# A change to a kernel

A Trainium2 kernel in raw Bass. Each change is traced through the code before it is run; then its result is given, and at the end why.

## The inputs

From the reference program:

~~~python
kernel_name = 'mk_vit_tower_d1_tok_img768_r4_ab8a28'
~~~

The reference program's inputs, by name, type and shape:

~~~text
x: float32 [64, 3, 128, 128]
L0_tok_patch_w: float32 [192, 3, 16, 16]
L0_tok_patch_b: float32 [192]
L0_tok_ln_g: float32 [192]
L0_tok_ln_b: float32 [192]
L0_tok_qkv_w: float32 [192, 576]
L0_tok_qkv_b: float32 [576]
L0_tok_proj_w: float32 [192, 192]
L0_tok_proj_b: float32 [192]
L0_tok_ff1_w: float32 [192, 768]
L0_tok_ff1_b: float32 [768]
L0_tok_ff2_w: float32 [768, 192]
L0_tok_ff2_b: float32 [192]
L0_attn_in_proj_weight: float32 [576, 192]
L0_attn_in_proj_bias: float32 [576]
L0_attn_logit_scale: float32 [12, 1, 1]
L0_attn_head_scale: float32 [12, 1, 1]
L0_attn_out_w: float32 [192, 192]
L0_attn_out_b: float32 [192]
L0_ffn_wq: float32 [192, 192]
L0_ffn_bq: float32 [192]
L0_ffn_wk: float32 [192, 192]
L0_ffn_bk: float32 [192]
L0_ffn_wv: float32 [192, 192]
L0_ffn_bv: float32 [192]
L0_ffn_wo: float32 [192, 192]
L0_ffn_bo: float32 [192]
L0_ffn_ln1_g: float32 [192]
L0_ffn_ln1_b: float32 [192]
L0_ffn_ln2_g: float32 [192]
L0_ffn_ln2_b: float32 [192]
L0_ffn_fc1_w: float32 [768, 192]
L0_ffn_fc1_b: float32 [768]
L0_ffn_fc2_w: float32 [192, 768]
L0_ffn_fc2_b: float32 [192]
L0_ffn_r_ln_g: float32 [192]
L0_ffn_r_ln_b: float32 [192]
L0_ffn_r_in_w: float32 [128, 192]
L0_ffn_r_in_b: float32 [128]
L0_ffn_r_o1_w: float32 [128, 256]
L0_ffn_r_o1_b: float32 [128]
L0_ffn_r_o2_w: float32 [64, 128]
L0_ffn_r_o2_b: float32 [64]
L0_ffn_r_o3_w: float32 [4, 64]
L0_ffn_r_o3_b: float32 [4]
L0_ffn_lra_down: float32 [3, 64, 192]
L0_ffn_lra_up: float32 [3, 192, 64]
~~~

## The kernel

This version passes the check below. Parts that the changes do not touch are left out, as marked.

~~~python
from contextlib import ExitStack
import numpy as np
# ... lines 3 to 8 stand in the diff
AX = mybir.AxisListType.X
IMAGES, SEQ, DIM, HEADS, MLP = 64, 64, 192, 12, 768
PATCH, CHANNELS = 16, 3
FEATS = CHANNELS * PATCH * PATCH
P = 128
HALF = DIM // 2
HD = DIM // HEADS
HH = HEADS // 2
TOKENS = IMAGES * SEQ
GROUP = 512
TILES = GROUP // P
GROUPS = TOKENS // GROUP
KP = FEATS // P
KM = MLP // P
PART = 256
PARTS = TOKENS // PART
UNITS = 2 * TOKENS // P
UPP = 2 * PART // P
UPG = 8
RHD, RH2, BITS = 128, 64, 2
RANK3 = 192
ROW = DIM + 8
# ... lines 31 to 36 stand in the diff
        body(i, lambda lag, i=i: 0 <= i - lag < turns)
    with engine.Fori(lags + 1, turns) as i:
        body(i, lambda lag: True)
    for i in range(turns, turns + lags):
        body(i, lambda lag, i=i: 0 <= i - lag < turns)
def sweep_pairs(engine, turns, lags, body):
# ... lines 43 to 49 left out
def wait(engine, sem, value):
    if isinstance(value, int) and value <= 0:
        return
    engine.wait_ge(sem, value)
def waits(engine, *pairs):
    values = [v for _, v in pairs]
    for v in values:
        if not isinstance(v, int):
            engine.compute_val(v)
    for (sem, _), value in zip(pairs, values):
        wait(engine, sem, value)
class Memory:
    def __init__(self, nc, ctx, phase):
        self.nc, self.ctx, self.phase, self.held = nc, ctx, phase, []
        ctx.callback(self.clear)
# ... lines 65 to 72 stand in the diff
        self.held.append(self.nc.alloc_semaphore(f"{self.phase}_{name}"))
        return self.held[-1]
    def sems(self, name, n):
        return [self.sem(f"{name}{i}") for i in range(n)]
def load_weights(nc, mem, w, ins):
    done = {k: mem.sem(f"loaded_{k}") for k in ("patch", "ff", "tok", "cos", "ffn")}
    counts = dict.fromkeys(done, 0)
    plan = {k: [] for k in done}
    def take(which, dst, src):
        plan[which].append((dst, src))
        counts[which] += 16
    def chunked(which, name, key, rows, chunks, cols, bias=None):
        w[name] = mem.sb(name, [rows + (bias is not None), chunks, cols])
# ... lines 86 to 91 left out
    def spread(which, name, key, cols):
        w[name] = mem.sb(name, [P, cols])
        take(which, w[name][:, :], ins[key].rearrange("(a n) -> a n", a=1).to_broadcast([P, cols]))
    def plain(which, name, key, rows, cols):
        w[name] = mem.sb(name, [rows, cols])
# ... lines 97 to 103 left out
    chunked("ff", "ff1", "tok_ff1_w", HALF, 2, MLP, "tok_ff1_b")
    chunked("ff", "ff2", "tok_ff2_w", P, KM, DIM)
    column("ff", "ff2_col", "tok_ff2_b", HALF, 2)
    spread("ff", "ff2_b", "tok_ff2_b", DIM)
# ... lines 108 to 114 left out
    chunked("ffn", "r_in_raw", "r_in_w", HALF, 2, RHD)
    chunked("ffn", "ffn_qkv_raw", "ffn_qkv_w", HALF, 2, 3 * DIM)
    chunked("ffn", "fc1_raw", "fc1_w", HALF, 2, MLP)
# ... lines 118 to 120 left out
    chunked("ffn", "r_o1", "r_o1_w", RHD, 2, RHD)
    column("ffn", "r_o1_b", "ffn_r_o1_b", RHD, 1)
    plain("ffn", "r_o2", "r_o2_w", RHD, RH2)
# ... lines 124 to 131 left out
    w["fold_bias"] = mem.sb("fold_bias", [1, RHD + 3 * DIM + MLP])
    for at, key, n in ((0, "ffn_r_in_b", RHD), (RHD, "ffn_qkv_b", 3 * DIM), (RHD + 3 * DIM, "ffn_fc1_b", MLP)):
        take("ffn", w["fold_bias"][0:1, at:at + n], ins[key].rearrange("(a n) -> a n", a=1))
    w["done"], w["counts"], w["plan"] = done, counts, plan
def start_loads(engine, w, which):
    for dst, src in w["plan"][which]:
        engine.dma_start(dst, src).then_inc(w["done"][which], 16)
def layer(pe, out, lhs, rhs):
# ... lines 140 to 145 stand in the diff
    return slice(n * size, (n + 1) * size)
def patch_phase(nc, w, patches, x1_dram, y_dram):
    with ExitStack() as ctx:
        mem = Memory(nc, ctx, "patch")
        raw = mem.sb("raw", [P, 2, KP, GROUP])
        xr = mem.sb("xr", [P, TILES, DIM])
        stats = mem.sb("stats", [P, TILES, 6])
        mv = mem.sb("mv", [P, TILES, 2])
        vare = mem.sb("vare", [P, TILES])
        power = mem.sb("power", [P, TILES])
        rstd = mem.sb("rstd", [P, TILES])
        posb = mem.sb("posb", [P, DIM])
# ... lines 158 to 164 stand in the diff
        ps_t = [mem.ps(f"ps_t{i}") for i in range(2)]
        ps_h = [mem.ps(f"ps_h{i}") for i in range(2)]
        ps_y = [mem.ps(f"ps_y{i}") for i in range(2)]
        raw_loaded = mem.sems("raw_loaded", 2)
        const_set = mem.sem("const_set")
        posb_set = mem.sem("posb_set")
        patched = mem.sem("patched")
        evacuated = mem.sem("evacuated")
        counted = mem.sem("counted")
        measured = mem.sem("measured")
        varied = mem.sem("varied")
        rooted = mem.sem("rooted")
        normed = mem.sem("normed")
# ... lines 178 to 183 stand in the diff
        y_summed = mem.sem("y_summed")
        y_ready = mem.sem("y_ready")
        x1_stored = mem.sem("x1_stored")
        y_stored = mem.sem("y_stored")
        with nc.Block() as block:
            @block.sync
            def _(sp):
                start_loads(sp, w, "patch")
                sp.dma_start(raw[:, 0, :, :], patches[0]).then_inc(raw_loaded[0], 16)
                start_loads(sp, w, "ff")
                def turn(i, par, active):
                    if active(0) and not (isinstance(i, int) and i == 0):
                        wait(sp, patched, TILES * (i - 1))
                        sp.dma_start(raw[:, par, :, :], patches[i]).then_inc(raw_loaded[par], 16)
                    if isinstance(i, int) and i == 1:
# ... lines 199 to 207 left out
            def _(pe):
                pe.wait_ge(w["done"]["patch"], w["counts"]["patch"])
                pe.wait_ge(const_set, 2)
                def turn(i, par, active):
                    if active(1):
                        wait(pe, placed, TILES * i)
                        for c in range(2):
                            wait(pe, xt_ready, 2 * (i - 2) + c + 1 if not (isinstance(i, int) and i < 2) else 0)
                            for t in range(TILES):
                                last = pe.transpose(ps_t[c][0:HALF, span(t, P)], x1[:, t, span(c, HALF)], w["ident"][:, :])
                            last.then_inc(turned, 1)
                    if active(0):
                        wait(pe, raw_loaded[par], 16 * (i // 2 + 1) if isinstance(i, int) else 8 * (i - par) + 16)
                        for t in range(TILES):
                            wait(pe, evacuated, TILES * i + t - 1)
                            layer(pe, ps_patch[t % 2][:, 0:DIM],
                                  [raw[:, par, k, span(t, P)] for k in range(KP)],
# ... lines 225 to 235 stand in the diff
                                if m == 0:
                                    wait(pe, gelued, KM * (i - 1) + k + 1)
                                last = pe.matmul(ps_y[m][0:HALF, :], w["ff2"][:, k, span(m, HALF)], hT[:, k, :],
                                                 start=(k == 0), stop=(k == KM - 1))
                            last.then_inc(y_summed, 1)
                sweep_pairs(pe, GROUPS, 1, turn)
            @block.scalar
            def _(act):
                act.wait_ge(w["done"]["ff"], w["counts"]["ff"])
                def turn(i, par, active):
                    if active(1):
                        for k in range(KM):
                            wait(act, hidden, KM * (i - 1) + k + 1)
                            act.activation(hT[:, k, :], ps_h[k % 2][:, :], ACT.Gelu_apprx_tanh).then_inc(gelued, 1)
# ... lines 250 to 255 left out
                        for a in range(2):
                            act.dma_start(y_dram[2 * (i - 1) + a], yT[:, :, span(a, PART)]).then_inc(y_stored, 16)
                sweep_pairs(act, GROUPS, 1, turn)
            @block.gpsimd
            def _(pool):
                pool.memset(power[:, :], -0.5).then_inc(const_set, 1)
                pool.wait_ge(w["done"]["patch"], w["counts"]["patch"])
                pool.tensor_tensor(posb[:, :], w["ln_b"][:, :], w["pe"][:, :], ALU.add).then_inc(posb_set, 1)
                pool.wait_ge(const_set, 2)
# ... lines 265 to 272 left out
                        wait(pool, x1_stored, 16 * i)
                        wait(pool, turned, 2 * i)
                        for t in range(TILES):
                            wait(pool, gained, TILES * i + t + 1)
                            pool.tensor_tensor(x1[:, t, :], xg[:, t, :], posb[:, :], ALU.add).then_inc(placed, 1)
# ... lines 278 to 291 stand in the diff
                            dve.tensor_tensor(xr[:, t, :], ps_patch[t % 2][:, 0:DIM], w["patch_b"][:, :], ALU.add).then_inc(evacuated, 1)
                            wait(dve, evacuated, TILES * i + t + 1)
                            dve.bn_stats(stats[:, t, :], xr[:, t, :]).then_inc(counted, 1)
                            dve.drain()
                            dve.bn_aggr(mv[:, t, :], stats[:, t, :]).then_inc(measured, 1)
                        wait(dve, measured, TILES * i + TILES)
                        dve.tensor_scalar(vare[:, :], mv[:, :, 1], EPS, None, ALU.add).then_inc(varied, 1)
                        wait(dve, rooted, i + 1)
                        wait(dve, gained, TILES * i)
# ... lines 301 to 306 stand in the diff
    qkv_w = w[{"tok": "tok_qkv", "cos": "cos_qkv", "ffn": "ffn_qkv"}[kind]]
    proj_w = w[{"tok": "tok_proj", "cos": "cos_proj", "ffn": "ffn_proj"}[kind]]
    loaded = w["done"][kind], w["counts"][kind]
    L_S, L_V, L_VCOPY = (9, 6, 8) if cos else (4, 5, 5)
    L_SUM, L_T, L_PV = L_S + 1, L_S + 3, L_S + 4
    L_PROJ = L_PV + 1
# ... lines 313 to 316 left out
    with ExitStack() as ctx:
        mem = Memory(nc, ctx, kind)
        xT = mem.sb("xT", [HALF + 1, 2, 2, PART])
# ... lines 320 to 356 left out
        const_set = mem.sem("const_set")
# ... lines 358 to 406 left out
        with nc.Block() as block:
            @block.sync
            def _(sp):
                def load(j, par):
                    wait(sp, v_mm, j - 1)
                    sp.dma_start(xT[0:HALF, par, :, :], x_src(j)).then_inc(x_loaded[par], 16)
# ... lines 413 to 419 left out
                sp.wait_ge(const_set, 5)
                def step(i, u, active):
                    lag, at = (7, 0) if cos else (0, 1)
                    j, par, _, r = part(i, u, lag)
                    if active(lag) and r == at:
                        waits(sp, (qk_ready if cos else k_ready, 2 * j + 2 if cos else j + 1), (scored, UPP * (j - 1)))
                        for h in range(HH):
                            rows = span(h, HD)
                            sp.dma_start(kmask[rows, par, :, h, :], qkT[rows, par, 2:4, :]).then_inc(kmask_loaded[par], 16)
                    if not cos:
                        j, par, _, r = part(i, u, L_PROJ + 1)
                        if active(L_PROJ + 1) and r == UPP - 1:
                            wait(sp, out_ready, 2 * (j + 1))
                            sp.dma_start(out_dram[j], outb[:, par, :, :]).then_inc(stored[par], 16)
                            if not (isinstance(j, int) and j + 2 >= PARTS):
                                load_res(j + 2, par)
                    j, par, _, r = part(i, u, L_V)
                    if active(L_V) and r == 0 and not (isinstance(j, int) and j + 2 >= PARTS):
# ... lines 438 to 443 left out
            def _(pe):
                pe.wait_ge(*loaded)
                pe.wait_ge(const_set, 5)
                def project_part(out, cols, par, into):
                    for m in range(2):
                        c0 = cols + m * HALF
                        last = layer(pe, out[0:HALF, span(m, PART)],
                                     [qkv_w[0:HALF, 0, c0:c0 + HALF], qkv_w[0:HALF + 1, 1, c0:c0 + HALF]],
                                     [xT[0:HALF, par, 0, :], xT[0:HALF + 1, par, 1, :]])
                    last.then_inc(into, 1)
                def step(i, u, active):
                    if active(L_S):
# ... lines 456 to 461 left out
                        for a in range(2):
                            cols = slice(t * P + a * SEQ, t * P + (a + 1) * SEQ)
                            last = pe.matmul(ps_s[ring][span(a, SEQ), 0:HH * SEQ], qkT[:, par, c, cols],
                                             kmask[:, par, c, :, cols], start=True, stop=True)
                        last.then_inc(scored, 1)
                    if active(L_T):
# ... lines 468 to 470 left out
                        for b in range(3):
                            last = pe.transpose(ps_pt[ring][:, span(b, P)],
                                                probs[:, (u - L_T) % 4, 2 * b:2 * b + 2, :].rearrange("p h k -> p (h k)"),
                                                w["ident"][:, :])
                        last.then_inc(turned, 1)
                    j, par, before, r = part(i, u, L_N)
                    if cos and active(L_N) and r == 0:
                        for t in range(2):
                            wait(pe, qkn_ready, 2 * j + t + 1)
                            wait(pe, qk_copied, 2 * min(j + 1, PARTS - 1) + t + 1 if isinstance(j, int) else 2 * (j + 1) + t + 1)
                            for m in range(4):
                                last = pe.transpose(ps_x[t][0:HALF, span(m, P)], qkn[:, t, span(m, HALF)], w["ident"][:, :])
                            last.then_inc(qkt, 1)
# ... lines 484 to 492 left out
                    if active(L_V) and r == 0:
                        if cos:
                            wait(pe, v_ready, j)
                        else:
                            wait(pe, k_ready, min(j + 2, PARTS) if isinstance(j, int) else j + 2)
                        for a in range(4):
                            for odd in range(2):
                                c0 = V0 + odd * HALF
                                last = layer(pe, ps_v[span(odd, SEQ), span(a, HALF)],
                                             [xT[0:HALF, par, 0, span(a, SEQ)], xT[0:HALF + 1, par, 1, span(a, SEQ)]],
                                             [qkv_w[0:HALF, 0, c0:c0 + HALF], qkv_w[0:HALF + 1, 1, c0:c0 + HALF]])
                        last.then_inc(v_mm, 1)
                    if active(L_PV):
# ... lines 506 to 512 left out
                        for a in range(2):
                            for b in range(3):
                                last = pe.matmul(ps_o[span(b, 2 * HD), c * P + a * SEQ:c * P + (a + 1) * SEQ],
                                                 vblk[:, par, 2 * t + a, 3 * c + b, :], probsT[:, ring, b, span(a, SEQ)],
                                                 start=True, stop=True)
                        last.then_inc(mixed, 1)
                    j, par, before, r = part(i, u, 0)
                    if active(0) and cos and r == 0:
                        wait(pe, x_loaded[par], 16 * (before + 1))
                        for t in range(2):
                            wait(pe, qk_ready, 2 * (j - 2) + t + 1 if not (isinstance(j, int) and j < 2) else 0)
                            wait(pe, qk_copied, 2 * (j - 1) + t + 1 if not (isinstance(j, int) and j < 1) else 0)
                            layer(pe, ps_x[t][:, 0:2 * DIM], [xT[0:HALF, par, 0, span(t, P)], xT[0:HALF + 1, par, 1, span(t, P)]],
                                  [qkv_w[0:HALF, 0, 0:2 * DIM], qkv_w[0:HALF + 1, 1, 0:2 * DIM]]).then_inc(qk_mm, 1)
                    if not cos and active(L_PROJ):
                        j, par, before, r = part(i, u, L_PROJ)
                        if r % 2:
# ... lines 530 to 532 left out
                            layer(pe, ps_r[:, 0:DIM], [oT[0:HALF, t, 0, :], oT[0:HALF + 1, t, 1, :]],
# ... lines 534 to 536 left out
            def _(act):
# ... lines 538 to 540 left out
                def step(i, u, active):
# ... lines 542 to 552 left out
                    if active(0) and cos and r == 1:
                        for t in range(2):
                            wait(act, qk_mm, 2 * j + t + 1)
                            wait(act, norm_summed, 2 * (j - 1) + t + 1 if not (isinstance(j, int) and j == 0) else 0)
                            act.activation(square[:, t, :], ps_x[t][:, 0:2 * DIM], ACT.Square).then_inc(squared, 1)
                            wait(act, qkn_ready, 2 * (j - 1) + t + 1 if not (isinstance(j, int) and j == 0) else 0)
# ... lines 559 to 578 left out
                    if cos and active(L_N) and r == 0:
                        for t in range(2):
# ... lines 581 to 584 left out
                            act.activation(qkT[0:HALF, par, :, span(t, P)],
                                           ps_x[t][0:HALF, :].rearrange("p (c t) -> p c t", c=4), ACT.Copy).then_inc(qk_ready, 1)
                    j, par, before, r = part(i, u, L_VCOPY)
                    if active(L_VCOPY) and r == 0:
                        wait(act, v_mm, j + 1)
                        wait(act, mixed, UPP * (j - 1))
                        for odd in range(2):
                            last = act.activation(vblk[span(odd, SEQ), par, :, :, span(odd, HD)],
                                                   ps_v[span(odd, SEQ), 0:4 * HALF].rearrange("p (a b d) -> p a b d", a=4, d=HD),
                                                  ACT.Copy)
                        last.then_inc(v_ready, 1)
                run(act, step)
            @block.gpsimd
            def _(pool):
                pool.memset(kmask[:, 0, :, :, :], 0.0).then_inc(const_set, 1)
                pool.memset(kmask[:, 1, :, :, :], 0.0).then_inc(const_set, 1)
# ... lines 601 to 626 left out
            def _(dve):
                dve.memset(xT[HALF:HALF + 1, :, :, :], 1.0).then_inc(const_set, 1)
                dve.memset(qkT[HALF:P, :, :, :], 0.0).then_inc(const_set, 1)
                if not cos:
                    dve.memset(oT[HALF:HALF + 1, :, :, :], 1.0)
                dve.memset(vblk[:, :, :, :, :], 0.0).then_inc(const_set, 1)
# ... lines 633 to 638 left out
                dve.wait_ge(const_set, 5)
                def step(i, u, active):
# ... lines 641 to 652 left out
                    if active(L_S):
# ... lines 654 to 659 left out
                        dve.tensor_tensor(shifted[:, ring, :, :], scores,
                                          rowmax[:, ring, :].unsqueeze(2).to_broadcast([P, HH, SEQ]), ALU.subtract).then_inc(shift_done, 1)
# ... lines 662 to 669 left out
                    if cos and active(0) and r == 1:
# ... lines 671 to 679 left out
                        dve.tensor_scalar(rnorm[:, :, :].bitcast(I32), floor2[:, :, :].bitcast(I32), -0.5, float(RSQRT_BITS),
                                          ALU.mult, ALU.add).then_inc(guessed, 1)
                    j, par, before, r = part(i, u, 4)
                    if cos and active(4) and r == 0:
# ... lines 684 to 695 left out
                        for t in range(2):
                            wait(dve, qk_copied, 2 * j + t + 1)
                            wait(dve, qkt, 2 * (j - 1) + t + 1 if not (isinstance(j, int) and j == 0) else 0)
# ... lines 699 to 705 left out
                        wait(dve, kmask_loaded[par], 16 * HH * before)
                        dve.tensor_copy(qkT[0:HALF, par, 2:4, :],
                                        ps_x[0][0:HALF, :].rearrange("p (c t) -> p c t", c=2)).then_inc(k_ready, 1)
                run(dve, step)
def mlp_phase(nc, w, x2_dram, h_dram, big):
    with ExitStack() as ctx:
# ... lines 712 to 718 stand in the diff
        mv = mem.sb("mv", [P, TILES, 2])
        vare = mem.sb("vare", [P, TILES])
        power = mem.sb("power", [P, TILES])
        rstd = mem.sb("rstd", [P, TILES])
        un = mem.sb("un", [P, TILES, DIM])
        ps_t = [mem.ps(f"ps_t{i}") for i in range(2)]
        ps_u = [mem.ps(f"ps_u{i}") for i in range(2)]
        ps_h = [mem.ps(f"ps_h{i}") for i in range(2)]
        ps_f = [mem.ps(f"ps_f{i}") for i in range(2)]
        const_set = mem.sem("const_set")
# ... lines 729 to 734 stand in the diff
        summed = mem.sem("summed")
        added = mem.sem("added")
        counted, measured = mem.sem("counted"), mem.sem("measured")
        varied, rooted = mem.sem("varied"), mem.sem("rooted")
        normed = mem.sem("normed")
        u_turned = mem.sem("u_turned")
        u_ready = mem.sem("u_ready")
        h_stored = mem.sem("h_stored")
        with nc.Block() as block:
            @block.sync
            def _(sp):
# ... lines 746 to 754 left out
            @block.tensor
            def _(pe):
                pe.wait_ge(const_set, 2)
                def turn(i, active):
                    if active(1):
# ... lines 760 to 767 stand in the diff
                            wait(pe, u_ready, 2 * (i - 3) + c + 1 if not (isinstance(i, int) and i < 3) else 0)
                            for t in range(TILES):
                                last = pe.transpose(ps_u[c][0:HALF, span(t, P)], un[:, t, span(c, HALF)], w["ident"][:, :])
                            last.then_inc(u_turned, 1)
                    if active(0):
                        wait(pe, x2_loaded, 16 * (i + 1))
                        for c in range(2):
                            wait(pe, xt_ready, 2 * (i - 1) + c + 1 if not (isinstance(i, int) and i < 1) else 0)
                            for t in range(TILES):
                                last = pe.transpose(ps_t[c][0:HALF, span(t, P)], x2[:, t, span(c, HALF)], w["ident"][:, :])
                            last.then_inc(turned, 1)
                    if active(1):
                        wait(pe, gelued, KM * i)
                        for t in range(TILES):
                            wait(pe, added, TILES * (i - 1) + t - 1)
                            layer(pe, ps_f[t % 2][:, 0:DIM], [hT[:, k, span(t, P)] for k in range(KM)],
# ... lines 784 to 786 left out
            def _(act):
                def turn(i, active):
                    if active(1):
                        for k in range(KM):
                            wait(act, hidden, KM * (i - 1) + k + 1)
                            wait(act, summed, TILES * (i - 1))
                            act.activation(hT[:, k, :], ps_h[k % 2][:, :], ACT.Gelu_apprx_tanh).then_inc(gelued, 1)
# ... lines 794 to 801 left out
            def _(pool):
                pool.memset(power[:, :], -0.5).then_inc(const_set, 1)
                pool.wait_ge(const_set, 2)
# ... lines 805 to 807 left out
                        wait(pool, added, TILES * (i - 1))
                        pool.tensor_tensor(x2b[:, :, :], x2[:, :, :],
                                           w["ff2_b"][:, :].unsqueeze(1).to_broadcast([P, TILES, DIM]), ALU.add).then_inc(biased, 1)
                        wait(pool, varied, i)
                        pool.tensor_tensor(rstd[:, :], vare[:, :], power[:, :], ALU.pow).then_inc(rooted, 1)
# ... lines 813 to 825 stand in the diff
                        for t in range(TILES):
                            n = TILES * (i - 1) + t + 1
                            wait(dve, summed, n)
                            dve.tensor_tensor(h[:, t, :], ps_f[t % 2][:, 0:DIM], x2b[:, t, :], ALU.add).then_inc(added, 1)
                            wait(dve, added, n)
# ... lines 831 to 837 left out
                        for t in range(TILES):
                            last = dve.tensor_scalar(un[:, t, :], h[:, t, :], mv[:, t, 0:1], rstd[:, t:t + 1],
                                                     ALU.subtract, ALU.mult)
                        last.then_inc(normed, 1)
                sweep(dve, GROUPS, 2, turn)
def fold_phase(nc, w):
    jobs = (("r_in", "r_ln", RHD, 0), ("ffn_qkv", "ln1", 3 * DIM, RHD), ("fc1", "ln2", MLP, RHD + 3 * DIM))
    pieces = [(name, norm, a, min(a + 512, n), at) for name, norm, n, at in jobs for a in range(0, n, 512)]
    with ExitStack() as ctx:
        mem = Memory(nc, ctx, "fold")
        bias_row = mem.sb("bias_row", [1, RHD + 3 * DIM + MLP])
# ... lines 849 to 853 left out
        with nc.Block() as block:
            @block.tensor
            def _(pe):
                pe.wait_ge(w["done"]["ffn"], w["counts"]["ffn"])
                for (name, norm, a, b, at), bank in zip(pieces, banks):
                    raw = w[name + "_raw"]
                    layer(pe, bank[0:1, 0:b - a], [w[norm + "_b"][:, c:c + 1] for c in range(2)],
                          [raw[:, c, a:b] for c in range(2)]).then_inc(shifted, 1)
            @block.vector
            def _(dve):
                dve.wait_ge(w["done"]["ffn"], w["counts"]["ffn"])
                dve.wait_ge(w["done"]["cos"], w["counts"]["cos"])
# ... lines 866 to 872 left out
                for n, (name, norm, a, b, at) in enumerate(pieces):
# ... lines 874 to 878 left out
            def _(sp):
# ... lines 880 to 883 left out
def router_phase(nc, w, big, h_dram, h4_dram, z_dram, bits_dram, zn_dram):
    with ExitStack() as ctx:
        mem = Memory(nc, ctx, "router")
        oT = mem.sb("oT", [HALF + 1, 2, GROUP])
# ... lines 888 to 900 left out
        znT = mem.sb("znT", [HALF + 1, 2, GROUP])
        eT = mem.sb("eT", [P, GROUP])
        esum = mem.sb("esum", [P, 8])
        emean = mem.sb("emean", [P, 8])
        h1 = mem.sb("h1", [P, GROUP])
        h2 = mem.sb("h2", [RH2 + 1, GROUP])
# ... lines 907 to 911 left out
        ps_t = [mem.ps(f"ps_t{i}") for i in range(2)]
        ps_e, ps_1, ps_2, ps_l = (mem.ps(f"ps_{x}") for x in "e12l")
        const_set = mem.sem("const_set")
# ... lines 915 to 935 left out
        with nc.Block() as block:
            @block.sync
            def _(sp):
                def turn(i, active):
# ... lines 940 to 947 left out
                    if active(2):
                        wait(sp, znt_ready, 2 * (i - 1))
                        for a in range(2):
                            sp.dma_start(zn_dram[2 * (i - 2) + a], znT[0:HALF, :, span(a, PART)]).then_inc(zn_stored, 16)
# ... lines 952 to 960 left out
            def _(pe):
                pe.wait_ge(const_set, 5)
                def turn(i, active):
                    if active(3):
                        wait(pe, mean_ready, i - 2)
                        wait(pe, h1_ready, i - 3)
                        layer(pe, ps_1[:, :].rearrange("p (b n) -> p b n", n=SEQ), [w["r_o1"][:, 0, :], w["r_o1"][:, 1, :]],
                              [eT[:, :].rearrange("p (b n) -> p b n", n=SEQ),
                               emean[:, :].unsqueeze(2).to_broadcast([P, 8, SEQ])]).then_inc(h1_mm, 1)
                    if active(1):
                        wait(pe, o_ready, 2 * i)
                        for t in range(TILES):
                            wait(pe, added, TILES * (i - 1) + t - 1)
                            layer(pe, ps_a[t % 2][:, 0:DIM], halves(oT, span(t, P)),
# ... lines 975 to 979 left out
                    if active(2):
                        wait(pe, zn_ready, i - 1)
                        for c in range(2):
                            wait(pe, znt_ready, 2 * (i - 3) + c + 1 if not (isinstance(i, int) and i < 3) else 0)
                            for t in range(TILES):
                                last = pe.transpose(ps_t[c][0:HALF, span(t, P)], zn[:, t, span(c, HALF)], w["ident"][:, :])
                            last.then_inc(turned, 1)
                    if active(3):
                        wait(pe, h2_ready, i - 2)
                        wait(pe, route_step, RS * (i - 3))
                        for t in range(TILES):
                            last = pe.matmul(ps_l[:, span(t, 2 * BITS)], h2[:, span(t, P)], w["r_o3"][:, :], start=True, stop=True)
                        last.then_inc(l_mm, 1)
                    if active(2):
                        wait(pe, znt_ready, 2 * (i - 1))
                        wait(pe, e_ready, i - 2)
                        layer(pe, ps_e[:, :], [w["r_in"][0:HALF, 0, :], w["r_in"][0:HALF + 1, 1, :]],
                              halves(znT, slice(0, GROUP))).then_inc(e_mm, 1)
                sweep(pe, GROUPS, 3, turn)
            @block.scalar
            def _(act):
                def turn(i, active):
# ... lines 1002 to 1015 left out
                    if active(2):
                        for c in range(2):
# ... lines 1018 to 1020 left out
                            act.activation(znT[0:HALF, c, :], ps_t[c][0:HALF, :], ACT.Copy).then_inc(znt_ready, 1)
# ... lines 1022 to 1026 left out
            def _(pool):
                pool.memset(power[:, :], -0.5).then_inc(const_set, 1)
                pool.wait_ge(const_set, 5)
# ... lines 1030 to 1037 left out
            def _(dve):
                dve.memset(oT[HALF:HALF + 1, :, :], 1.0).then_inc(const_set, 1)
                dve.memset(znT[HALF:HALF + 1, :, :], 1.0).then_inc(const_set, 1)
                dve.memset(h2[RH2:RH2 + 1, :], 1.0).then_inc(const_set, 1)
                dve.memset(route[:, :, :], 0.0).then_inc(const_set, 1)
                dve.wait_ge(const_set, 5)
                def turn(i, active):
                    if active(1):
# ... lines 1046 to 1064 left out
                        for t in range(TILES):
                            dve.tensor_scalar(z[:, t, :], h4[:, t, :], mv[:, t, 0:1], rstd[:, t:t + 1],
                                              ALU.subtract, ALU.mult).then_inc(z_ready, 1)
# ... lines 1068 to 1070 left out
                        for t in range(TILES):
                            last = dve.tensor_scalar(zn[:, t, :], z[:, t, :], rz[:, t:t + 1], None, ALU.mult)
                        last.then_inc(zn_ready, 1)
                    if active(3):
# ... lines 1075 to 1079 left out
                        pairs = logits[:, :, :].rearrange("p t (b l) -> p t b l", l=2)
                        dve.tensor_tensor(beat[:, :, :], pairs[:, :, :, 1], pairs[:, :, :, 0], ALU.is_gt).then_inc(route_step, 1)
# ... lines 1082 to 1086 left out
                        dve.tensor_tensor(route[:, :, 3], route[:, :, 1], both[:, :], ALU.subtract).then_inc(route_step, 1)
                        dve.tensor_tensor(route[:, :, 4], route[:, :, 0], both[:, :], ALU.subtract).then_inc(route_step, 1)
                        dve.scalar_tensor_tensor(beat[:, :, 0], route[:, :, 0], -1.0, route[:, :, 1], ALU.mult, ALU.subtract).then_inc(select_step, 1)
# ... lines 1090 to 1101 left out
def last_phase(nc, w, h5_dram, bits_dram, h4_dram, out_dram):
    with ExitStack() as ctx:
        mem = Memory(nc, ctx, "last")
        h5 = mem.sb("h5", [P, TILES, DIM])
        h5r = mem.sb("h5r", [P, TILES, DIM])
        bits = mem.sb("bits", [P, TILES, 8])
        h4 = mem.sb("h4", [P, TILES, DIM])
        select = mem.sb("select", [P, TILES, 8])
        stats = mem.sb("stats", [P, TILES, 6])
        mv = mem.sb("mv", [P, TILES, 2])
        vare = mem.sb("vare", [P, TILES])
# ... lines 1113 to 1119 stand in the diff
        outT = mem.sb("outT", [HALF, 2, GROUP])
        down = mem.sb("down", [P, TILES, RANK3])
        downT = mem.sb("downT", [HALF, 2, GROUP])
        base = mem.sb("base", [P, TILES, DIM])
        fin = mem.sb("fin", [P, TILES, DIM])
        ps_t = [mem.ps(f"ps_t{i}") for i in range(2)]
        ps_h = [mem.ps(f"ps_h{i}") for i in range(2)]
        ps_f = [mem.ps(f"ps_f{i}") for i in range(2)]
        ps_d = [mem.ps(f"ps_d{i}") for i in range(2)]
        const_set = mem.sem("const_set")
        h5_loaded, r_loaded, s_loaded = mem.sem("h5_loaded"), mem.sem("r_loaded"), mem.sem("s_loaded")
        counted, measured = mem.sem("counted"), mem.sem("measured")
# ... lines 1132 to 1137 stand in the diff
        biased = mem.sem("biased")
        out_ready = mem.sem("out_ready")
        o_turned, ot_ready = mem.sem("o_turned"), mem.sem("ot_ready")
        downed, down_ready = mem.sem("downed"), mem.sem("down_ready")
        d_turned, dt_ready = mem.sem("d_turned"), mem.sem("dt_ready")
        upped = mem.sem("upped")
# ... lines 1144 to 1146 left out
        with nc.Block() as block:
            @block.sync
            def _(sp):
# ... lines 1150 to 1167 left out
            def _(pe):
                pe.wait_ge(const_set, 2)
                def transposes(source, into, rows=HALF):
                    for c in range(2):
                        for t in range(TILES):
                            last = pe.transpose(ps_t[c][0:rows, span(t, P)], source[:, t, span(c, HALF)], w["ident"][:, :])
                        last.then_inc(into, 1)
                def second(i, t):
                    wait(pe, biased, TILES * (i - 2) + t - 1)
                    layer(pe, ps_f[t % 2][:, 0:DIM], [hT[:, k, span(t, P)] for k in range(KM)],
# ... lines 1178 to 1188 stand in the diff
                        wait(pe, xt_ready, 2 * (i - 1) if not isinstance(i, int) else 2 * min(i - 1, GROUPS))
                        transposes(out, o_turned)
                    if active(1):
                        wait(pe, normed, i)
                        wait(pe, ot_ready, 2 * (i - 2))
                        if isinstance(i, int):
                            wait(pe, dt_ready, 2 * (i - 3))
                        transposes(xn, turned)
                    if active(3):
                        wait(pe, ot_ready, 2 * (i - 2))
                        for t in range(TILES):
# ... lines 1200 to 1204 left out
                            layer(pe, ps_d[t % 2][:, 0:RANK3], [outT[:, c, span(t, P)] for c in range(2)],
# ... lines 1206 to 1210 left out
                    if active(3):
                        wait(pe, down_ready, TILES * (i - 2))
                        wait(pe, xt_ready, 2 * i if not isinstance(i, int) else 2 * min(i, GROUPS))
# ... lines 1214 to 1217 left out
                    if active(3):
                        wait(pe, dt_ready, 2 * (i - 2))
                        for t in range(TILES):
                            if t >= 2:
                                wait(pe, fin_ready, TILES * (i - 3) + t - 1)
                            layer(pe, ps_d[t % 2][:, 0:DIM], [downT[:, c, span(t, P)] for c in range(2)],
# ... lines 1224 to 1226 left out
            def _(act):
                def turn(i, active):
                    if active(2):
                        for k in range(KM):
                            wait(act, hidden, KM * (i - 2) + k + 1)
                            wait(act, summed, TILES * (i - 2))
                            act.activation(hT[:, k, :], ps_h[k % 2][:, :], ACT.Gelu).then_inc(gelued, 1)
                    if active(3):
                        for c in range(2):
                            wait(act, o_turned, 2 * (i - 3) + c + 1)
                            wait(act, downed, TILES * (i - 3))
                            act.activation(outT[:, c, :], ps_t[c][0:HALF, :], ACT.Copy).then_inc(ot_ready, 1)
                        for c in range(2):
                            wait(act, d_turned, 2 * (i - 3) + c + 1)
                            wait(act, upped, TILES * (i - 3))
                            act.activation(downT[:, c, :], ps_t[c][0:HALF, :], ACT.Copy).then_inc(dt_ready, 1)
                sweep(act, GROUPS, 3, turn)
            @block.gpsimd
            def _(pool):
                pool.memset(power[:, :], -0.5).then_inc(const_set, 1)
                pool.wait_ge(const_set, 2)
# ... lines 1248 to 1251 left out
                    if active(3):
                        wait(pool, s_loaded, 32 * (i - 2))
                        wait(pool, out_ready, TILES * (i - 2))
                        wait(pool, fin_ready, TILES * (i - 3))
                        pool.tensor_tensor(base[:, :, :], h4[:, :, :], out[:, :, :], ALU.add).then_inc(based, 1)
# ... lines 1257 to 1263 stand in the diff
                        for t in range(TILES):
                            n = TILES * (i - 1) + t + 1
                            dve.bn_stats(stats[:, t, :], h5[:, t, :]).then_inc(counted, 1)
                            dve.drain()
                            dve.bn_aggr(mv[:, t, :], stats[:, t, :]).then_inc(measured, 1)
# ... lines 1269 to 1271 left out
                        wait(dve, turned, 2 * (i - 1))
                        for t in range(TILES):
                            last = dve.tensor_scalar(xn[:, t, :], h5[:, t, :], mv[:, t, 0:1], rstd[:, t:t + 1],
                                                     ALU.subtract, ALU.mult)
                        last.then_inc(normed, 1)
# ... lines 1277 to 1283 stand in the diff
                            wait(dve, downed, TILES * (i - 3) + t + 1)
                            if t == 0:
                                wait(dve, d_turned, 2 * (i - 3))
                            dve.tensor_tensor(down[:, t, :].rearrange("p (k r) -> p k r", k=3),
                                              ps_d[t % 2][:, 0:RANK3].rearrange("p (k r) -> p k r", k=3),
# ... lines 1289 to 1311 left out
def vit_tower(nc, ins, out, scratch):
    tiles4 = lambda x: x.rearrange("(g t) p f -> g p t f", t=TILES)
    tiles2 = lambda x: x.rearrange("(g t) p f -> g p t f", t=2)
    s = scratch
    with ExitStack() as ctx:
# ... lines 1317 to 1324 stand in the diff
            mlp_phase(nc, w, tiles4(s["x2"]), tiles4(s["h"]), big)
            attention_phase(nc, w, "cos", lambda j: big[0:HALF, :, bass.ds(PART * j, PART)], None, None, big)
            fold_phase(nc, w)
            router_phase(nc, w, big, tiles4(s["h"]), tiles4(s["h4"]), tiles4(s["zb"])[:, :, :, 0:DIM],
                         tiles4(s["zb"])[:, :, :, DIM:ROW], s["zn"])
# ... lines 1330 to 1334 left out
COLUMNS = {"tok_ff2_b": HALF, "head_scale": HALF, "ffn_r_o1_b": RHD, "ffn_r_o2_b": RH2, **dict.fromkeys(NORMS, HALF)}
UNSPREAD = [k for k in COLUMNS if k != "tok_ff2_b"]
def positions():
    pos = np.arange(SEQ, dtype=np.float32)[:, None]
    i = np.arange(DIM // 2, dtype=np.float32)[None, :]
# ... lines 1340 to 1343 left out
def lay_out(inputs):
    x = {k.replace("L0_", ""): np.asarray(v) for k, v in inputs.items()}
    side = x["x"].shape[2] // PATCH
    tokens = x["x"].reshape(IMAGES, CHANNELS, side, PATCH, side, PATCH).transpose(1, 3, 5, 0, 2, 4).reshape(KP, P, GROUPS, GROUP)
    def qkv(wt):
        v = wt[..., 2 * DIM:].reshape(*wt.shape[:-1], HEADS // 2, 2, HD)
        v = np.swapaxes(v, -3, -2).reshape(*wt.shape[:-1], DIM)
        return np.concatenate([wt[..., :2 * DIM], v], axis=-1)
    a = {
# ... lines 1353 to 1355 left out
        "ident": np.eye(P, dtype=np.float32),
# ... lines 1357 to 1379 left out
def kernel(**inputs):
# ... lines 1381 to 1384 left out
    ins = {k: nc.dram_tensor(f"in_{k}", v.shape, mybir.dt.from_np(v.dtype), kind="ExternalInput").ap() for k, v in arrays.items()}
    out = nc.dram_tensor("out", (TOKENS // P, P, DIM), F32, kind="ExternalOutput").ap()
    scratch = {k: nc.dram_tensor(f"scratch_{k}", shape, F32, kind="Internal").ap() for k, shape in SCRATCH.items()}
# ... lines 1388 to 1390 left out
~~~

## The check

Each version is built for the chip and then run in the instruction-level simulator with its race detector on. The run must end, and the outputs must be finite and agree with the reference within bounds. A version can fail by a data race, a semaphore race, a deadlock, NaN or inf, wrong values, a read of memory that it has not written, or a refusal by the build. The simulator fills memory that was never written with NaN and refuses most reads of bytes that still belong to an earlier tile. The race detector takes semaphore waits and drains, with what follows from them, as order. Queue order serves between TensorE's matmuls and transposes, except in the row-tile case below; on another engine it does not order a compute instruction's write after an earlier compute instruction's read, whatever the distance. It also counts as data races, when nothing orders them, two engines on one PSUM bank and 32-partition quadrant, reads included; two matmuls from different row tiles of one tiling mode into one bank and quadrant; and two Pool instructions in which different Q7 cores both read or both write the same 16 partitions, the cores being counted from each operand's start partition. A wait on an engine's compute instruction covers its earlier compute instructions. Most reads of SBUF or PSUM bytes last written under another tensor's name are refused, padding included.

## Change 1, to the kernel above

~~~diff
--- before.py
+++ after.py
@@ -3,6 +3,7 @@
 import concourse.bass as bass
 from concourse import mybir
 F32 = mybir.dt.float32
+F32R = mybir.dt.float32r
 I32 = mybir.dt.int32
 ALU = mybir.AluOpType
 ACT = mybir.ActivationFunctionType
@@ -31,6 +32,7 @@
 EPS = 1e-5
 LOGIT_SCALE_MAX = float(np.log(100.0))
 NORM_MIN2 = 1e-24
+HIGH_BITS = -(1 << 12)
 RSQRT_BITS = 0x5F3759DF
 def sweep(engine, turns, lags, body):
     for i in range(lags + 1):
@@ -65,8 +67,8 @@
     def clear(self):
         self.nc.clear_and_free_semaphores(self.held)
         self.nc.all_engine_barrier()
-    def sb(self, name, shape):
-        return self.ctx.enter_context(self.nc.sbuf_tensor(f"{self.phase}_{name}", shape, F32))
+    def sb(self, name, shape, dtype=F32):
+        return self.ctx.enter_context(self.nc.sbuf_tensor(f"{self.phase}_{name}", shape, dtype))
     def ps(self, name, shape=(P, 512)):
         return self.ctx.enter_context(self.nc.psum_tensor(f"{self.phase}_{name}", list(shape), F32))
     def sem(self, name):
@@ -140,6 +142,20 @@
     for n, (a, b) in enumerate(zip(lhs, rhs)):
         last = pe.matmul(out, a, b, start=(n == 0), stop=(n == len(lhs) - 1))
     return last
+def split_layer(pe, out, lhs, rhs):
+    pairs = [(a[m], b[n]) for a, b in zip(lhs, rhs) for m, n in ((0, 0), (0, 1), (1, 0))]
+    for n, (a, b) in enumerate(pairs):
+        last = pe.matmul(out, a, b, start=(n == 0), stop=(n == len(pairs) - 1))
+    return last
+def split(dve, x, masked, high, low, steps, n):
+    dve.tensor_scalar(masked.bitcast(I32), x.bitcast(I32), HIGH_BITS, None, ALU.bitwise_and).then_inc(steps, 1)
+    wait(dve, steps, n + 1)
+    dve.tensor_copy(high, masked).then_inc(steps, 1)
+    return dve.tensor_tensor(low, x, masked, ALU.subtract)
+def split_chunk(high, low, k):
+    return [(high[0:HALF + c, c, span(k, P)], low[0:HALF + c, c, span(k, P)]) for c in range(2)]
+def split_halves(x):
+    return [(x[0:HALF + c, 0, c, :], x[0:HALF + c, 1, c, :]) for c in range(2)]
 def halves(x, cols):
     return [x[0:HALF, 0, cols], x[0:HALF + 1, 1, cols]]
 def span(n, size):
@@ -158,7 +174,8 @@
         xn = mem.sb("xn", [P, TILES, DIM])
         xg = mem.sb("xg", [P, TILES, DIM])
         x1 = mem.sb("x1", [P, TILES, DIM])
-        xT = mem.sb("xT", [HALF + 1, 2, GROUP])
+        xm = mem.sb("xm", [HALF, GROUP])
+        xT = mem.sb("xT", [HALF + 1, 2, 2, GROUP], F32R)
         hT = mem.sb("hT", [P, KM, GROUP])
         yT = mem.sb("yT", [HALF, 2, GROUP])
         ps_patch = [mem.ps(f"ps_patch{i}") for i in range(2)]
@@ -178,6 +195,9 @@
         gained = mem.sem("gained")
         placed = mem.sem("placed")
         turned = mem.sem("turned")
+        weight_step = mem.sem("weight_step")
+        weight_split = mem.sem("weight_split")
+        xt_step = mem.sem("xt_step")
         xt_ready = mem.sem("xt_ready")
         hidden = mem.sem("hidden")
         gelued = mem.sem("gelued")
@@ -225,11 +245,11 @@
                                   [w["patch_w"][:, k, :] for k in range(KP)]).then_inc(patched, 1)
                     if active(1):
                         wait(pe, w["done"]["ff"], w["counts"]["ff"])
+                        wait(pe, weight_split, 1)
                         wait(pe, xt_ready, 2 * i)
                         for k in range(KM):
                             wait(pe, gelued, KM * (i - 1) + k - 1)
-                            layer(pe, ps_h[k % 2][:, :], [w["ff1"][0:HALF, 0, span(k, P)], w["ff1"][0:HALF + 1, 1, span(k, P)]],
-                                  halves(xT, slice(0, GROUP))).then_inc(hidden, 1)
+                            split_layer(pe, ps_h[k % 2][:, :], split_chunk(w["ff1_high"], w["ff1_low"], k), split_halves(xT)).then_inc(hidden, 1)
                         for m in range(2):
                             wait(pe, y_ready, 2 * (i - 1) + m - 1)
                             for k in range(KM):
@@ -278,14 +298,16 @@
                 sweep_pairs(pool, GROUPS, 1, turn)
             @block.vector
             def _(dve):
-                dve.memset(xT[HALF:HALF + 1, :, :], 1.0).then_inc(const_set, 1)
+                dve.memset(xT[HALF:HALF + 1, 0, :, :], 1.0)
+                dve.memset(xT[HALF:HALF + 1, 1, :, :], 0.0).then_inc(const_set, 1)
                 dve.wait_ge(w["done"]["patch"], w["counts"]["patch"])
                 def turn(i, par, active):
                     if active(1):
                         for c in range(2):
                             wait(dve, turned, 2 * (i - 1) + c + 1)
                             wait(dve, hidden, KM * (i - 1))
-                            dve.tensor_copy(xT[0:HALF, c, :], ps_t[c][0:HALF, :]).then_inc(xt_ready, 1)
+                            split(dve, ps_t[c][0:HALF, :], xm[:, :], xT[0:HALF, 0, c, :], xT[0:HALF, 1, c, :],
+                                  xt_step, 4 * (i - 1) + 2 * c).then_inc(xt_ready, 1)
                     if active(0):
                         for t in range(TILES):
                             wait(dve, patched, TILES * i + t + 1)
@@ -301,6 +323,10 @@
                         for t in range(TILES):
                             dve.tensor_scalar(xn[:, t, :], xr[:, t, :], mv[:, t, 0:1], rstd[:, t:t + 1],
                                               ALU.subtract, ALU.mult).then_inc(normed, 1)
+                    if isinstance(i, int) and i == 0:
+                        dve.wait_ge(w["done"]["ff"], w["counts"]["ff"])
+                        split(dve, w["ff1"][:, :, :], w["masked"][:, :, :], w["ff1_high"][:, :, :], w["ff1_low"][:, :, :],
+                              weight_step, 0).then_inc(weight_split, 1)
                 sweep_pairs(dve, GROUPS, 1, turn)
 def attention_phase(nc, w, kind, x_src, res_dram, out_dram, big):
     cos = kind == "cos"
@@ -712,7 +738,8 @@
         mem = Memory(nc, ctx, "mlp")
         x2 = mem.sb("x2", [P, TILES, DIM])
         x2b = mem.sb("x2b", [P, TILES, DIM])
-        xT = mem.sb("xT", [HALF + 1, 2, GROUP])
+        xm = mem.sb("xm", [HALF, GROUP])
+        xT = mem.sb("xT", [HALF + 1, 2, 2, GROUP], F32R)
         hT = mem.sb("hT", [P, KM, GROUP])
         h = mem.sb("h", [P, TILES, DIM])
         stats = mem.sb("stats", [P, TILES, 6])
@@ -729,6 +756,7 @@
         x2_loaded = mem.sem("x2_loaded")
         biased = mem.sem("biased")
         turned = mem.sem("turned")
+        xt_step = mem.sem("xt_step")
         xt_ready = mem.sem("xt_ready")
         hidden = mem.sem("hidden")
         gelued = mem.sem("gelued")
@@ -760,8 +788,7 @@
                         wait(pe, xt_ready, 2 * i)
                         for k in range(KM):
                             wait(pe, gelued, KM * (i - 1) + k - 1)
-                            layer(pe, ps_h[k % 2][:, :], [w["ff1"][0:HALF, 0, span(k, P)], w["ff1"][0:HALF + 1, 1, span(k, P)]],
-                                  halves(xT, slice(0, GROUP))).then_inc(hidden, 1)
+                            split_layer(pe, ps_h[k % 2][:, :], split_chunk(w["ff1_high"], w["ff1_low"], k), split_halves(xT)).then_inc(hidden, 1)
                     if active(2):
                         wait(pe, normed, i - 1)
                         for c in range(2):
@@ -813,13 +840,15 @@
                 sweep(pool, GROUPS, 2, turn)
             @block.vector
             def _(dve):
-                dve.memset(xT[HALF:HALF + 1, :, :], 1.0).then_inc(const_set, 1)
+                dve.memset(xT[HALF:HALF + 1, 0, :, :], 1.0)
+                dve.memset(xT[HALF:HALF + 1, 1, :, :], 0.0).then_inc(const_set, 1)
                 def turn(i, active):
                     if active(0):
                         for c in range(2):
                             wait(dve, turned, 2 * i + c + 1)
                             wait(dve, hidden, KM * i)
-                            dve.tensor_copy(xT[0:HALF, c, :], ps_t[c][0:HALF, :]).then_inc(xt_ready, 1)
+                            split(dve, ps_t[c][0:HALF, :], xm[:, :], xT[0:HALF, 0, c, :], xT[0:HALF, 1, c, :],
+                                  xt_step, 4 * i + 2 * c).then_inc(xt_ready, 1)
                     if active(1):
                         wait(dve, biased, i)
                         wait(dve, h_stored, 16 * (i - 1))
@@ -1113,7 +1142,8 @@
         power = mem.sb("power", [P, TILES])
         rstd = mem.sb("rstd", [P, TILES])
         xn = mem.sb("xn", [P, TILES, DIM])
-        xT = mem.sb("xT", [HALF + 1, 2, GROUP])
+        xm = mem.sb("xm", [HALF, GROUP])
+        xT = mem.sb("xT", [HALF + 1, 2, 2, GROUP], F32R)
         hT = mem.sb("hT", [P, KM, GROUP])
         ffb = mem.sb("ffb", [P, 2, DIM])
         out = mem.sb("out", [P, TILES, DIM])
@@ -1132,6 +1162,9 @@
         varied, rooted = mem.sem("varied"), mem.sem("rooted")
         normed = mem.sem("normed")
         turned = mem.sem("turned")
+        weight_step = mem.sem("weight_step")
+        weight_split = mem.sem("weight_split")
+        xt_step = mem.sem("xt_step")
         xt_ready = mem.sem("xt_ready")
         hidden, gelued = mem.sem("hidden"), mem.sem("gelued")
         summed = mem.sem("summed")
@@ -1178,11 +1211,11 @@
                           [w["fc2"][:, k, :] for k in range(KM)]).then_inc(summed, 1)
                 def turn(i, active):
                     if active(2):
+                        wait(pe, weight_split, 1)
                         wait(pe, xt_ready, 2 * (i - 1))
                         for k in range(KM):
                             wait(pe, gelued, KM * (i - 2) + k - 1)
-                            layer(pe, ps_h[k % 2][:, :], [w["fc1"][0:HALF, 0, span(k, P)], w["fc1"][0:HALF + 1, 1, span(k, P)]],
-                                  halves(xT, slice(0, GROUP))).then_inc(hidden, 1)
+                            split_layer(pe, ps_h[k % 2][:, :], split_chunk(w["fc1_high"], w["fc1_low"], k), split_halves(xT)).then_inc(hidden, 1)
                     if active(3):
                         wait(pe, out_ready, TILES * (i - 2))
                         wait(pe, dt_ready, 2 * (i - 3))
@@ -1257,7 +1290,10 @@
                 sweep(pool, GROUPS, 3, turn)
             @block.vector
             def _(dve):
-                dve.memset(xT[HALF:HALF + 1, :, :], 1.0).then_inc(const_set, 1)
+                dve.memset(xT[HALF:HALF + 1, 0, :, :], 1.0)
+                dve.memset(xT[HALF:HALF + 1, 1, :, :], 0.0).then_inc(const_set, 1)
+                split(dve, w["fc1"][:, :, :], w["masked"][:, :, :], w["fc1_high"][:, :, :], w["fc1_low"][:, :, :],
+                      weight_step, 0).then_inc(weight_split, 1)
                 def turn(i, active):
                     if active(1):
                         wait(dve, h5_loaded, 16 * i)
@@ -1277,7 +1313,8 @@
                         for c in range(2):
                             wait(dve, turned, 2 * (i - 1) + c + 1)
                             wait(dve, hidden, KM * (i - 1))
-                            dve.tensor_copy(xT[0:HALF, c, :], ps_t[c][0:HALF, :]).then_inc(xt_ready, 1)
+                            split(dve, ps_t[c][0:HALF, :], xm[:, :], xT[0:HALF, 0, c, :], xT[0:HALF, 1, c, :],
+                                  xt_step, 4 * (i - 1) + 2 * c).then_inc(xt_ready, 1)
                     if active(3):
                         wait(dve, s_loaded, 32 * (i - 2))
                         for t in range(TILES):
@@ -1317,8 +1354,10 @@
         mem = Memory(nc, ctx, "weights")
         w = {}
         load_weights(nc, mem, w, ins)
-        for name, cols in (("r_in", RHD), ("ffn_qkv", 3 * DIM), ("fc1", MLP)):
+        for name, cols in (("r_in", RHD), ("ffn_qkv", 3 * DIM), ("fc1", MLP), ("masked", MLP)):
             w[name] = mem.sb(name, [HALF + 1, 2, cols])
+        for name in ("ff1_high", "ff1_low", "fc1_high", "fc1_low"):
+            w[name] = mem.sb(name, [HALF + 1, 2, MLP], F32R)
         patch_phase(nc, w, ins["patches"], tiles4(s["x1"]), s["y"])
         attention_phase(nc, w, "tok", lambda j: s["y"][j], tiles2(s["x1"]), tiles2(s["x2"]), None)
         with nc.sbuf_tensor("by_token", [HALF, 2, TOKENS], F32) as big:
~~~

### Trace

1. The diff, hunk by hunk.
- Lines 3 and 31: names `F32R` and `HIGH_BITS = -(1 << 12)`.
- Line 65: `sb` takes a dtype.
- Line 140: `split_layer`, `split`, `split_chunk` and `split_halves`.
- Patch phase: `xm` [96, 512] added, `xT` becomes [97, 2, 2, 512] F32R; semaphores `weight_step`, `weight_split`, `xt_step`. PE waits on `weight_split` and runs four groups' worth of pairs from the high and low tensors. DVE has two memsets, `split` per c, and a weight split when i is 0.
- MLP phase: the same, without a weight split.
- Last phase: the same, with `fc1` split before the sweep.
- `vit_tower`: `masked` (F32) and `ff1_high`, `ff1_low`, `fc1_high`, `fc1_low` (F32R), each [97, 2, 768].
Correction to the PE line: `split_layer` gives 2 chunks × 3 terms = 6 matmuls per k, in one accumulation group.

2. Shapes and flags of the matmuls. For c = 0, `split_chunk` gives `high[0:96, 0, ...]`, 128 columns; for c = 1, `high[0:97, 1, ...]`. `split_halves` gives `x[0:96, 0, 0, :]`, `x[0:96, 1, 0, :]`, and for c = 1 97 rows. Contractions match, and the output is 128 × 512 fp32, one bank. Terms are (high, high), (high, low), (low, high), with `start` on n = 0 and `stop` on n = 5. Both operands of each matmul are F32R. The omitted low × low term is about 2^-22 relative or less, so values hold. The groups alternate between `ps_h[0]` and `ps_h[1]`, still behind the `gelued` wait.

3. The ones row. `xT[96, 0, :, :]` is 1.0 and `xT[96, 1, :, :]` is 0.0. With c = 1 the bias contributes high·1 + high·0 + low·1, which is the bias. Only the second memset increments `const_set`, but a wait on it covers the earlier DVE memset. The count stays 2: one from Pool, one from DVE.

4. Legality of `split`. The first instruction reads `ps_t[c][0:96, :]` as int32 and writes `xm` in SBUF: element-wise AND with -4096, which clears the low 12 bits. The Trainium skill says that bit-vector mode passes raw bits and treats the immediate as a raw pattern. The subtract takes one PSUM input and one SBUF input, which is within the one-PSUM-input rule. All operands start at partition 0. Nothing illegal shows.

5. Read after write inside `split`. `masked` is written with `.then_inc(steps, 1)`, then `wait(dve, steps, n + 1)`. In the patch phase at i = 1, c = 0, n = 0: the AND brings `xt_step` to 1, the wait is for 1, the copy brings it to 2. At c = 1, n = 2: the AND brings it to 3, and the wait is for 3. At i = 2, c = 0, n = 4: it goes to 5, and the wait is for 5. At i = 8, c = 1, n = 30: 31. Each wait can only be met by the AND before it; only DVE increments. The MLP phase with 4·i + 2c starts at i = 0, so it is consistent too. The last phase starts at i = 1 with 4(i-1), consistent.

6. Can PE overwrite `ps_t[c]` during the subtract, which now reads it a second time? `xt_ready` is incremented by the subtract, the last reader, and PE waits `xt_ready, 2 * (i - 2) + c + 1` before the next transposes. That line closes it, and it covers the copy as well.

7. Can the new `xT` writes overtake PE's reads? `wait(dve, hidden, KM * (i - 1))` stands before each split: at i = 2 it is 6, all hidden groups of turn 1. Writes of high and low both follow it.

8. Is the single scratch `xm` safe when the split runs again? The two calls use the same `xm[:, :]`. Patch phase, i = 1, DVE order:
- `wait turned 1`, `wait hidden 0` (skipped).
- AND writes `xm`; wait `xt_step` 1.
- Copy reads `xm` into `xT[0:96, 0, 0, :]`.
- Subtract reads `xm` and `ps_t[0]`, increments `xt_ready` to 1.
- c = 1: `wait turned 2`, `wait hidden 0` (skipped).
- AND writes `xm` again, from `ps_t[1]`.
What orders this write after the copy's and the subtract's reads? The `xt_step` wait for 3 comes after the AND, and the wait for 1 came before both reads. `xt_ready` is not waited for by DVE. The remaining wait is `turned` 2, raised by PE after transposes into `ps_t[1]`; PE's wait there is `xt_ready, 0` at i = 1, which is nothing, so PE may have raised `turned` to 2 before DVE began. There is no drain between the two calls. The race check states that queue order on an engine other than TensorE does not order a write after an earlier read, so these are two unordered accesses to `xm`.

9. A middle turn, i = 4. PE's c = 1 transposes wait `xt_ready, 2 * 2 + 2 = 6`, which is turn 3's second split. Turn 4's c = 0 subtract makes `xt_ready` 7, which nothing on the way to the c = 1 AND requires. `hidden` 18 is turn 3's work. The race repeats on every trip, last included. Between turns the c = 0 AND is covered: `turned` or `hidden` of the new turn follows `xt_ready` of the former.

10. The MLP and last phases have the same pair. MLP at i = 0: `turned` 2 needs `xt_ready` 0 only. Last phase: `turned` 2 and `hidden` 0. Both leave `xm` open in the same way.

11. Weight split. `dve.wait_ge(w["done"]["ff"], ...)` orders the DMAs, PE waits `weight_split, 1`, and `masked` is written once per phase with a barrier between phases. The split reads `w["ff1"][:, :, :]` and `w["fc1"][:, :, :]`, all 97 rows of both chunks, though matmuls take row 96 of chunk 1 only. Who writes row 96 of chunk 0? For `ff1` that is in lines 86 to 91, for `fc1` in the fold phase's left-out lines. This is a possible unwritten read, and the printed lines do not settle it.

12. Space: five weight tensors of 6144 bytes, plus `xm` 2048 and 4096 more for `xT` per phase. The total cannot be formed.

13. Weighing. The write to `xm` in the second split against the reads of the first is certain on the printed lines in three phases. The row 96 read would be met earlier in the program, but depends on lines left out. The forecast is a data race on `xm`, with an unwritten read as the second possibility.

Verdict before the run: it fails with a data race (chance of passing: 4 in 100).

### Result

The version was refused by the build.

~~~text
AssertionError: memset: ap has dtype dt.float32r, which MEMSET cannot write (the compiler back end fails NEFF generation with NCC_IXCG864, an ISA check); memset a float32 bitcast of the access pattern instead, ap.bitcast(dt.float32), which fills it with the constant's float32 bits (a float32r matmul truncates the low 12 mantissa bits of whatever the tile holds)
  line 1427, in kernel: vit_tower(nc, ins, out, scratch)
  line 1361, in vit_tower: patch_phase(nc, w, ins["patches"], tiles4(s["x1"]), s["y"])
  line 299, in patch_phase: @block.vector
  line 301, in _: dve.memset(xT[HALF:HALF + 1, 0, :, :], 1.0)
~~~

## Trying a fix

The message says that MEMSET cannot write `dt.float32r`. Its chain runs from line 1427 through 1361 and 299 to 301, the patch phase's `dve.memset(xT[HALF:HALF + 1, 0, :, :], 1.0)`. The change made `xT` an F32R tensor, and the memsets inherit its dtype. The 0.0 memset below it and both pairs in the MLP and last phases have the same slip; the build stopped at the first. Each needs a float32 view. The bits of 1.0 and 0.0 have no low mantissa bits to lose, and the matmuls still see F32R. Behind it stands the race of steps 8 to 10: a wait on `xt_ready` or an explicit drain must precede each reuse of `xm`. Step 11's row 96 of chunk 0 is likely unwritten, so the weight splits should take only the rows the matmuls read.

~~~diff
--- before.py
+++ after.py
@@ -299,6 +299,6 @@
             @block.vector
             def _(dve):
-                dve.memset(xT[HALF:HALF + 1, 0, :, :], 1.0)
-                dve.memset(xT[HALF:HALF + 1, 1, :, :], 0.0).then_inc(const_set, 1)
+                dve.memset(xT[HALF:HALF + 1, 0, :, :].bitcast(F32), 1.0)
+                dve.memset(xT[HALF:HALF + 1, 1, :, :].bitcast(F32), 0.0).then_inc(const_set, 1)
                 dve.wait_ge(w["done"]["patch"], w["counts"]["patch"])
                 def turn(i, par, active):
@@ -307,4 +307,5 @@
                             wait(dve, turned, 2 * (i - 1) + c + 1)
                             wait(dve, hidden, KM * (i - 1))
+                            wait(dve, xt_ready, 2 * (i - 1) + c)
                             split(dve, ps_t[c][0:HALF, :], xm[:, :], xT[0:HALF, 0, c, :], xT[0:HALF, 1, c, :],
                                   xt_step, 4 * (i - 1) + 2 * c).then_inc(xt_ready, 1)
@@ -326,6 +327,8 @@
                     if isinstance(i, int) and i == 0:
                         dve.wait_ge(w["done"]["ff"], w["counts"]["ff"])
-                        split(dve, w["ff1"][:, :, :], w["masked"][:, :, :], w["ff1_high"][:, :, :], w["ff1_low"][:, :, :],
-                              weight_step, 0).then_inc(weight_split, 1)
+                        for c in range(2):
+                            last = split(dve, w["ff1"][0:HALF + c, c, :], w["masked"][0:HALF + c, c, :],
+                                         w["ff1_high"][0:HALF + c, c, :], w["ff1_low"][0:HALF + c, c, :], weight_step, 2 * c)
+                        last.then_inc(weight_split, 1)
                 sweep_pairs(dve, GROUPS, 1, turn)
 def attention_phase(nc, w, kind, x_src, res_dram, out_dram, big):
@@ -841,6 +844,6 @@
             @block.vector
             def _(dve):
-                dve.memset(xT[HALF:HALF + 1, 0, :, :], 1.0)
-                dve.memset(xT[HALF:HALF + 1, 1, :, :], 0.0).then_inc(const_set, 1)
+                dve.memset(xT[HALF:HALF + 1, 0, :, :].bitcast(F32), 1.0)
+                dve.memset(xT[HALF:HALF + 1, 1, :, :].bitcast(F32), 0.0).then_inc(const_set, 1)
                 def turn(i, active):
                     if active(0):
@@ -848,4 +851,5 @@
                             wait(dve, turned, 2 * i + c + 1)
                             wait(dve, hidden, KM * i)
+                            wait(dve, xt_ready, 2 * i + c)
                             split(dve, ps_t[c][0:HALF, :], xm[:, :], xT[0:HALF, 0, c, :], xT[0:HALF, 1, c, :],
                                   xt_step, 4 * i + 2 * c).then_inc(xt_ready, 1)
@@ -1291,8 +1295,10 @@
             @block.vector
             def _(dve):
-                dve.memset(xT[HALF:HALF + 1, 0, :, :], 1.0)
-                dve.memset(xT[HALF:HALF + 1, 1, :, :], 0.0).then_inc(const_set, 1)
-                split(dve, w["fc1"][:, :, :], w["masked"][:, :, :], w["fc1_high"][:, :, :], w["fc1_low"][:, :, :],
-                      weight_step, 0).then_inc(weight_split, 1)
+                dve.memset(xT[HALF:HALF + 1, 0, :, :].bitcast(F32), 1.0)
+                dve.memset(xT[HALF:HALF + 1, 1, :, :].bitcast(F32), 0.0).then_inc(const_set, 1)
+                for c in range(2):
+                    last = split(dve, w["fc1"][0:HALF + c, c, :], w["masked"][0:HALF + c, c, :],
+                                 w["fc1_high"][0:HALF + c, c, :], w["fc1_low"][0:HALF + c, c, :], weight_step, 2 * c)
+                last.then_inc(weight_split, 1)
                 def turn(i, active):
                     if active(1):
@@ -1314,4 +1320,5 @@
                             wait(dve, turned, 2 * (i - 1) + c + 1)
                             wait(dve, hidden, KM * (i - 1))
+                            wait(dve, xt_ready, 2 * (i - 1) + c)
                             split(dve, ps_t[c][0:HALF, :], xm[:, :], xT[0:HALF, 0, c, :], xT[0:HALF, 1, c, :],
                                   xt_step, 4 * (i - 1) + 2 * c).then_inc(xt_ready, 1)
~~~

All six memsets write float32 views. Each new `xt_ready` wait asks for exactly the subtracts already issued, `2 * (i - 1) + c` or `2 * i + c`, so it cannot deadlock, and it covers the copy too. The weight steps run 0 to 4 with waits at 1 and 3, and `weight_split` still reaches 1. The residual risks are another build rule for F32R, the space total and the loop registers for one more wait. A pass is more likely than not. Chance of passing: 77 in 100.

The patched version passed the check.

The run confirms that the patched version passes the check; it was not run on a chip. The float32 views cure the build fault and keep the split. The `xt_ready` waits and row-limited weight splits were not tested alone; the latter rest on a guess at left-out lines. "Each reuse of `xm`" asks too much: at c = 0 the `hidden` wait already covers the earlier reads, so that wait adds nothing there.

## Why change 1 failed

What decides is the operand's own dtype: the rule, which comes from the message, is that a MEMSET may not write float32r; the cure it names, taken here, is a float32 view of the same bytes. Before the change the same memset stood on an F32 `xT`, whose dtype protected it.

On a chip. The build refuses this version, so no program exists and nothing reaches a chip.

The trace in hindsight. Step 3 went wrong. It checked the values, the ones row and the `const_set` count of the two memsets, but not their operand's dtype, which step 1 had recorded as F32R. Step 4 asked about legality for `split` only and ended with "Nothing illegal shows"; the memsets were never put to that test.

Step 1's "four groups' worth of pairs" was already corrected there to 6 matmuls. The race on `xm` in steps 8 to 10 fits the check's stated rule, but no run showed it. The patched version closes it with a wait on `xt_ready` in all three phases. Step 13 and the verdict named the wrong outcome, since the build stopped before any race could be checked.

Step 11's doubt about row 96 of chunk 0 was not run either. The patched version avoids the question by splitting rows `0:HALF + c` of each chunk, so its pass does not tell whether that row is written.

To carry over. When a tensor's dtype changes to float32r, check each instruction that writes it, constant fills included, for whether that instruction may write the dtype; a MEMSET may not, and a float32 bitcast of the access pattern serves instead.
